# A change to a kernel

A Trainium2 kernel in raw Bass. Each change is traced through the code before it is run; then its result is given, and at the end why.

## The inputs

From the reference program:

~~~python
kernel_name = 'mk_dlrm_tower_d1_rec_r8_547c8e'
~~~

The reference program's inputs, by name, type and shape:

~~~text
r_bottom_output: float32 [512, 128]
ids: int32 [512, 26]
tbl_0: float32 [125000, 128]
tbl_1: float32 [1000, 128]
tbl_2: float32 [1000, 128]
tbl_3: float32 [12500, 128]
tbl_4: float32 [1000, 128]
tbl_5: float32 [12500, 128]
tbl_6: float32 [12500, 128]
tbl_7: float32 [12500, 128]
tbl_8: float32 [1250, 128]
tbl_9: float32 [12500, 128]
tbl_10: float32 [12500, 128]
tbl_11: float32 [12500, 128]
tbl_12: float32 [1250, 128]
tbl_13: float32 [1250, 128]
tbl_14: float32 [12500, 128]
tbl_15: float32 [1250, 128]
tbl_16: float32 [1000, 128]
tbl_17: float32 [1000, 128]
tbl_18: float32 [1000, 128]
tbl_19: float32 [1250, 128]
tbl_20: float32 [1000, 128]
tbl_21: float32 [1000, 128]
tbl_22: float32 [1250, 128]
tbl_23: float32 [1250, 128]
tbl_24: float32 [1000, 128]
tbl_25: float32 [1000, 128]
W_top1: float32 [479, 512]
b_top1: float32 [512]
W_top2: float32 [512, 256]
b_top2: float32 [256]
W_top3: float32 [256, 1]
~~~

## The kernel

This version passes the check below.

~~~python
from contextlib import ExitStack
import concourse.bass as bass
from concourse import mybir
F32 = mybir.dt.float32
F32R = mybir.dt.float32r
I32 = mybir.dt.int32
ALU = mybir.AluOpType
ACT = mybir.ActivationFunctionType
B = 512
D = 128
TABLES = 26
NF = TABLES + 1
LANES = 128
TILES = B // LANES
Q = 4
QP = 32
U = LANES // Q
LOOKED_UP = [1, 2, 4, 16, 17, 18, 20, 21, 24]
LOOK_FROM = [0, 0, 0, 0, 0, 0, 0, 0, 2]
NL = len(LOOKED_UP)
EARLY = LOOK_FROM.count(0)
GATHERED = [i for i in range(TABLES) if i not in LOOKED_UP]
ORDERED = GATHERED + LOOKED_UP[EARLY:] + LOOKED_UP[:EARLY]
SLOTS = [0] + [i + 1 for i in ORDERED]
NG = len(GATHERED) + NL - EARLY
GROUP = 4
def gathered(t):
    return len(GATHERED) + sum(first > t for first in LOOK_FROM)
GROUPS = [[range(a, min(a + GROUP, gathered(t) + 1)) for a in range(1, gathered(t) + 1, GROUP)]
          for t in range(TILES)]
ROWS = 1000
KP = 125
KC = ROWS // KP
HALF = KC // 2
DELTAS = NF // 2
ZG = 9
ZC = NF // ZG
ZK = ZG * DELTAS
H1, H2 = 512, 256
M1, M2 = H1 // 128, H2 // 128
GM = (Q - 1) * QP + NF
UNIT = 8
UNITS = U // UNIT
BANKS = 4
WARM_UP = 12
OH_RING, HL_RING, RAW_RING = 3, 2, 3
def slot_of(j):
    return 1 + ORDERED.index(LOOKED_UP[j])
def turns_until(t, g):
    return sum(len(GROUPS[x]) for x in range(t)) + g + 1
def work_order():
    turns = [("turn", t, g) for t in range(TILES) for g in range(len(GROUPS[t]))]
    order = []
    for j in range(EARLY):
        order += [("compare", j, 0), ("look", j, 0)]
        if j:
            order.append(turns.pop(0))
    order.append(turns.pop(0))
    def turn(t, leave):
        while turns and turns[0][1] <= t and sum(x[1] <= t for x in turns) > leave:
            order.append(turns.pop(0))
    for t in range(TILES):
        turn(t, 2)
        if t >= 2:
            order.append(("l2", t - 2, 0))
        turn(t, 1)
        if t >= 2:
            order.append(("l3", t - 2, 0))
        turn(t, 0)
        if t >= 2:
            order.append(("pairs", t - 1, 0))
        order.append(("gram", t, 0))
        if t == 0:
            turn(1, 0)
            order += [("compare", j, 0) for j in range(EARLY, NL)]
        if t == 1:
            order += [("look", j, 0) for j in range(EARLY, NL)]
            order.append(("pairs", t - 1, 0))
        order.append(("gram", t, 1))
        if t >= 1:
            order.append(("l1", t - 1, 0))
    t = TILES - 1
    return order + [("pairs", t, 0), ("l2", t - 1, 0), ("l1", t, 0), ("l3", t - 1, 0), ("l2", t, 0), ("l3", t, 0)]
ORDER = work_order()
BANKS_OF = {"compare": [], "look": [0], "pairs": [0], "l1": [0, 1], "l2": [0, 1], "l3": [0], "gram": []}
USES = [(step, i, p) for step, i, part in ORDER for p in BANKS_OF.get(step, [part])]
def bank(step, i, part=0):
    return USES.index((step, i, part)) % BANKS
def tower(nc, bottom, ids, ids_t, tables, w1, b1, w2, b2, w3, out):
    ctx = ExitStack()
    with ctx:
        def sb(name, shape, dt=F32):
            return ctx.enter_context(nc.sbuf_tensor(name, shape, dt))
        def sem(name):
            return ctx.enter_context(nc.semaphore(name))
        ids_sb = sb("ids_sb", [128, TILES * TABLES], I32)
        bot = sb("bot", [128, B])
        rows = sb("rows", [128, TILES, NG, D])
        emb = sb("emb", [128, TILES, LANES, QP])
        gram = sb("gram", [128, 2, NF, U])
        pairs = sb("pairs", [128, NF - 1 + DELTAS, QP])
        z = sb("z", [128, NF * DELTAS])
        zt = sb("zt", [ZK, 2, ZC, LANES])
        h1 = sb("h1", [128, 2, M1, LANES])
        h2 = sb("h2", [128, 2, M2, LANES])
        y = sb("y", [1, B])
        raw = sb("raw", [KP, RAW_RING, KC * D])
        hi = sb("hi", [KP, HL_RING, KC * D], F32R)
        lo = sb("lo", [KP, HL_RING, KC * D], F32R)
        ids_b = sb("ids_b", [KP, HL_RING, B], I32)
        ids_f = sb("ids_f", [KP, HL_RING, B])
        onehot = sb("onehot", [KP, OH_RING, HALF, B], F32R)
        first_i = sb("first_i", [KP, 1], I32)
        first_f = sb("first_f", [KP, 1])
        ident = sb("ident", [128, 128])
        w1z = sb("w1z", [ZK, ZC, H1])
        w1b = sb("w1b", [128, H1])
        w2_sb = sb("w2_sb", [128, M1, H2])
        w3_sb = sb("w3_sb", [128, M2])
        b1_sb = sb("b1_sb", [128, M1])
        b2_sb = sb("b2_sb", [128, M2])
        ring = ctx.enter_context(nc.psum_tensor("ring", [128, BANKS, 512], F32))
        gps = ctx.enter_context(nc.psum_tensor("gps", [128, 2, UNIT, 128], F32))
        ids_in = sem("ids_in")
        bot_in = sem("bot_in")
        w_in = sem("w_in")
        raw_in = [sem(f"raw_in{k}") for k in range(RAW_RING)]
        idb_in = [sem(f"idb_in{j}") for j in range(NL)]
        rows_in = [[sem(f"rows_in{t}_{g}") for g in range(len(GROUPS[t]))] for t in range(TILES)]
        out_done = sem("out_done")
        ident_set = sem("ident_set")
        blank_set = sem("blank_set")
        ones_set = sem("ones_set")
        pad_set = sem("pad_set")
        row_set = sem("row_set")
        row_ready = sem("row_ready")
        idf_ready = sem("idf_ready")
        hi_ready = sem("hi_ready")
        lo_ready = sem("lo_ready")
        oh_ready = sem("oh_ready")
        oh_used = sem("oh_used")
        turned = sem("turned")
        emb_look = sem("emb_look")
        emb_bot = sem("emb_bot")
        emb_turned = sem("emb_turned")
        gram_done = sem("gram_done")
        cut_act = sem("cut_act")
        cut_dve = sem("cut_dve")
        pairs_ready = sem("pairs_ready")
        z_ready = sem("z_ready")
        pairs_done = sem("pairs_done")
        zt_ready = sem("zt_ready")
        l1_done = sem("l1_done")
        h1_act = sem("h1_act")
        h1_dve = sem("h1_dve")
        l2_done = sem("l2_done")
        h2_act = sem("h2_act")
        h2_dve = sem("h2_dve")
        l3_done = sem("l3_done")
        y_ready = sem("y_ready")
        def emb_slots(t, first, count):
            return emb[:, t, :, first:first + count].rearrange("d p f -> d f p")
        block = ctx.enter_context(nc.Block())
        @block.sync
        def _(sp):
            sp.dma_start(ids_sb[:], ids.rearrange("(p t) f -> p (t f)", t=TILES)).then_inc(ids_in, 16)
            def load_ids(j):
                if j >= HL_RING:
                    sp.wait_ge(idf_ready, j - HL_RING + 1)
                row = ids_t[LOOKED_UP[j]:LOOKED_UP[j] + 1, :]
                sp.dma_start(ids_b[:, j % HL_RING, :], row.broadcast_to([KP, B])).then_inc(idb_in[j], 16)
            for j in range(NL):
                load_ids(j)
                if j >= RAW_RING:
                    sp.wait_ge(lo_ready, j - RAW_RING + 1)
                sp.dma_start(raw[:, j % RAW_RING, :], tables[LOOKED_UP[j]].rearrange("(p k) d -> p (k d)", k=KC)
                             ).then_inc(raw_in[j % RAW_RING], 16)
                if j == RAW_RING - 1:
                    sp.dma_start(bot[:], bottom).then_inc(bot_in, 16)
                    sp.dma_start(w1z[:], w1[0:ZC * ZK, :].rearrange("(c k) n -> k c n", c=ZC)).then_inc(w_in, 16)
                    sp.dma_start(w1b[:], w1[ZC * ZK:, :]).then_inc(w_in, 16)
                    sp.dma_start(w2_sb[:], w2.rearrange("(c k) n -> k c n", c=M1)).then_inc(w_in, 16)
                    sp.dma_start(w3_sb[:], w3).then_inc(w_in, 16)
                    sp.dma_start(b1_sb[:], b1).then_inc(w_in, 16)
                    sp.dma_start(b2_sb[:], b2).then_inc(w_in, 16)
            sp.wait_ge(y_ready, TILES)
            sp.dma_start(out.rearrange("b o -> o b"), y[:]).then_inc(out_done, 16)
            sp.wait_ge(out_done, 16)
        @block.gpsimd
        def _(pool):
            nc.gpsimd.iota(first_i[:], pattern=[[1, 1]], base=0, channel_multiplier=-KC).then_inc(row_set, 1)
            pool.wait_ge(row_set, 1)
            pool.wait_ge(ones_set, 1)
            nc.gpsimd.affine_select(out=ident[:], in_=ident[:], compare_op=ALU.is_equal, fill=0.0, base=0,
                                    pattern=[[-1, 128]], channel_multiplier=1).then_inc(ident_set, 1)
            pool.wait_ge(ident_set, 1)
            nc.gpsimd.memset(gram[QP * (Q - 1):, :, :, :], 0.0).then_inc(blank_set, 1)
            pool.wait_ge(ids_in, 16)
            for t in range(TILES):
                for g, slots in enumerate(GROUPS[t]):
                    for slot in slots:
                        table = ORDERED[slot - 1]
                        col = t * TABLES + table
                        nc.gpsimd.indirect_dma_start(
                            out=rows[:, t, slot - 1, :], out_offset=None, in_=tables[table],
                            in_offset=bass.IndirectOffsetOnAxis(ap=ids_sb[:, col:col + 1], axis=0),
                        ).then_inc(rows_in[t][g], 16)
        @block.scalar
        def _(act):
            def float_ids(j):
                act.wait_ge(idb_in[j], 16)
                if j >= HL_RING:
                    act.wait_ge(oh_ready, 2 * (j - HL_RING + 1))
                if j == 0:
                    act.wait_ge(row_ready, 1)
                nc.scalar.activation(ids_f[:, j % HL_RING, :], ids_b[:, j % HL_RING, :], ACT.Identity,
                                     bias=first_f[:]).then_inc(idf_ready, 1)
            def split(j):
                act.wait_ge(raw_in[j % RAW_RING], 16 * (j // RAW_RING + 1))
                if j >= HL_RING:
                    act.wait_ge(oh_used, 2 * (j - HL_RING + 1))
                nc.scalar.copy(hi[:, j % HL_RING, :], raw[:, j % RAW_RING, :]).then_inc(hi_ready, 1)
            for step, t, part in ORDER:
                if step == "compare":
                    if t == 0:
                        for j in range(HL_RING):
                            float_ids(j)
                            split(j)
                elif step == "look":
                    if t and t + 1 < NL:
                        float_ids(t + 1)
                        split(t + 1)
                    act.wait_ge(oh_used, 2 * (t + 1))
                    first = LOOK_FROM[t]
                    n = TILES - first
                    nc.scalar.copy(emb[:, first:, :, slot_of(t)],
                                   ring[:, bank(step, t), 0:n * LANES].rearrange("d (p t) -> d t p", t=n)
                                   ).then_inc(emb_look, 1)
                    if t == 1:
                        act.wait_ge(bot_in, 16)
                        nc.scalar.copy(emb[:, :, :, 0], bot[:].rearrange("d (p t) -> d t p", t=TILES)
                                       ).then_inc(emb_bot, 1)
                elif step == "turn":
                    act.wait_ge(turned, turns_until(t, part))
                    b = bank(step, t, part)
                    slots = GROUPS[t][part]
                    n = len(slots)
                    nc.scalar.copy(emb_slots(t, slots[0], n),
                                   ring[:, b, 0:n * LANES].rearrange("d (f p) -> d f p", f=n)
                                   ).then_inc(emb_turned, 1)
                elif step == "gram":
                    if t == 0:
                        act.wait_ge(blank_set, 1)
                    if t >= 2:
                        act.wait_ge(pairs_ready, 2 * (t - 1))
                    for n in range(part * UNITS // 2, (part + 1) * UNITS // 2):
                        act.wait_ge(gram_done, t * UNITS + n + 1)
                        for q in (2, 3):
                            ins = nc.scalar.copy(
                                gram[QP * q:min(QP * q + QP, GM), t % 2, :, UNIT * n:UNIT * n + UNIT].rearrange("g f u -> g u f"),
                                gps[QP * q:min(QP * q + QP, GM), n % 2, :, NF * q:NF * q + NF])
                        ins.then_inc(cut_act, 1)
                elif step == "pairs":
                    if t >= 2:
                        act.wait_ge(l1_done, 2 * (t - 1))
                    act.wait_ge(pairs_done, t + 1)
                    b = bank(step, t)
                    nc.scalar.copy(zt[:, t % 2, :, :], ring[0:ZK, b, 0:ZC * LANES].rearrange("k (c p) -> k c p", c=ZC)
                                   ).then_inc(zt_ready, 1)
                elif step == "l1":
                    if t == 0:
                        act.wait_ge(w_in, 16 * 6)
                    if t >= 2:
                        act.wait_ge(l2_done, M2 * (t - 1))
                    b = bank(step, t, 0)
                    act.wait_ge(l1_done, 2 * t + 1)
                    for m in range(M1 // 2):
                        nc.scalar.activation(h1[:, t % 2, m, :], ring[:, b, m * LANES:(m + 1) * LANES], ACT.Relu,
                                             bias=b1_sb[:, m:m + 1]).then_inc(h1_act, 1)
                elif step == "l2":
                    if t >= 2:
                        act.wait_ge(l3_done, t - 1)
                    b = bank(step, t)
                    act.wait_ge(l2_done, M2 * t + 1)
                    nc.scalar.activation(h2[:, t % 2, 0, :], ring[:, b, 0:LANES], ACT.Relu,
                                         bias=b2_sb[:, 0:1]).then_inc(h2_act, 1)
                elif step == "l3":
                    b = bank(step, t)
                    act.wait_ge(l3_done, t + 1)
                    nc.scalar.copy(y[0:1, :].rearrange("o (u q t) -> o q u t", q=Q, t=TILES)[:, :, :, t],
                                   ring[0:1, b, 0:LANES].rearrange("o (q u) -> o q u", q=Q)
                                   ).then_inc(y_ready, 1)
        @block.vector
        def _(dve):
            nc.vector.memset(ident[:], 1.0).then_inc(ones_set, 1)
            dve.wait_ge(row_set, 1)
            nc.vector.tensor_copy(first_f[:], first_i[:]).then_inc(row_ready, 1)
            nc.vector.memset(emb[:, :, :, NF:QP], 0.0).then_inc(pad_set, 1)
            for step, t, part in ORDER:
                if step == "compare":
                    dve.wait_ge(idf_ready, t + 1)
                    first = LOOK_FROM[t]
                    numbers = ids_f[:, t % HL_RING, :].rearrange("r (p t) -> r p t", t=TILES)[:, :, first:]
                    width = LANES * (TILES - first)
                    for half in range(2):
                        n = 2 * t + half
                        if n >= OH_RING:
                            dve.wait_ge(oh_used, n - OH_RING + 1)
                        for k in range(HALF):
                            chunk = HALF * half + k
                            out_k = onehot[:, n % OH_RING, k, 0:width].rearrange("r (p t) -> r p t", p=LANES)
                            ins = nc.vector.tensor_scalar(out_k, numbers,
                                                          float(chunk), None, ALU.is_equal)
                        ins.then_inc(oh_ready, 1)
                        if half == 0:
                            dve.wait_ge(hi_ready, t + 1)
                            if t >= HL_RING:
                                dve.wait_ge(oh_used, 2 * (t - HL_RING + 1))
                            nc.vector.tensor_tensor(lo[:, t % HL_RING, :], raw[:, t % RAW_RING, :],
                                                    hi[:, t % HL_RING, :].bitcast(F32),
                                                    ALU.subtract).then_inc(lo_ready, 1)
                elif step == "gram":
                    if t >= 2:
                        dve.wait_ge(pairs_ready, 2 * (t - 1))
                    for n in range(part * UNITS // 2, (part + 1) * UNITS // 2):
                        dve.wait_ge(gram_done, t * UNITS + n + 1)
                        for q in (0, 1):
                            ins = nc.vector.tensor_copy(
                                gram[QP * q:QP * q + QP, t % 2, :, UNIT * n:UNIT * n + UNIT].rearrange("g f u -> g u f"),
                                gps[QP * q:QP * q + QP, n % 2, :, NF * q:NF * q + NF])
                        ins.then_inc(cut_dve, 1)
                    if part == 0:
                        continue
                    dve.wait_ge(cut_dve, UNITS * (t + 1))
                    dve.wait_ge(cut_act, UNITS * (t + 1))
                    if t:
                        dve.wait_ge(z_ready, t)
                    nc.vector.transpose(pairs[:, 0:NF - 1, :], gram[:, t % 2, 1:NF, :]).then_inc(pairs_ready, 1)
                    nc.vector.transpose(pairs[:, NF - 1:, :], gram[:, t % 2, 0:DELTAS, :]).then_inc(pairs_ready, 1)
                    dve.wait_ge(pairs_ready, 2 * (t + 1))
                    if t:
                        dve.wait_ge(pairs_done, t)
                    start = pairs[:, 0, 0:1]
                    picked = bass.AP(start.tensor, start.offset, [list(start.ap[0]), [QP + 1, NF], [QP, DELTAS]])
                    nc.vector.tensor_copy(z[:].rearrange("p (g e) -> p g e", g=NF), picked).then_inc(z_ready, 1)
                elif step == "l1":
                    if t == 0:
                        dve.wait_ge(w_in, 16 * 6)
                    if t >= 2:
                        dve.wait_ge(l2_done, M2 * (t - 1))
                    b = bank(step, t, 1)
                    dve.wait_ge(l1_done, 2 * t + 2)
                    for n in range(M1 // 2):
                        m = M1 // 2 + n
                        nc.vector.tensor_scalar(h1[:, t % 2, m, :], ring[:, b, n * LANES:(n + 1) * LANES],
                                                b1_sb[:, m:m + 1], 0.0, ALU.add, ALU.max).then_inc(h1_dve, 1)
                elif step == "l2":
                    if t >= 2:
                        dve.wait_ge(l3_done, t - 1)
                    b = bank(step, t, 1)
                    dve.wait_ge(l2_done, M2 * t + 2)
                    nc.vector.tensor_scalar(h2[:, t % 2, 1, :], ring[:, b, 0:LANES],
                                            b2_sb[:, 1:2], 0.0, ALU.add, ALU.max).then_inc(h2_dve, 1)
        @block.tensor
        def _(pe):
            def wait_emptied(step, t, part=0):
                n = USES.index((step, t, part))
                if n < BANKS:
                    return
                was, i, g = USES[n - BANKS]
                if was == "look":
                    pe.wait_ge(emb_look, i + 1)
                elif was == "turn":
                    pe.wait_ge(emb_turned, turns_until(i, g))
                elif was == "pairs":
                    pe.wait_ge(zt_ready, i + 1)
                elif was == "l1":
                    pe.wait_ge(h1_dve if g else h1_act, M1 // 2 * (i + 1))
                elif was == "l2":
                    pe.wait_ge(h2_dve if g else h2_act, i + 1)
                elif was == "l3":
                    pe.wait_ge(y_ready, i + 1)
            pe.wait_ge(ident_set, 1)
            for n in range(WARM_UP):
                nc.tensor.matmul(gps[:, 0, 0, :], ident[:], ident[:], start=True, stop=True)
            for step, t, part in ORDER:
                b = bank(step, t, part) if step not in ("gram", "compare") else None
                if step == "look":
                    wait_emptied(step, t)
                    pe.wait_ge(hi_ready, t + 1)
                    width = LANES * (TILES - LOOK_FROM[t])
                    for half in range(2):
                        n = 2 * t + half
                        pe.wait_ge(oh_ready, n + 1)
                        for part_of in (hi, lo):
                            if part_of is lo and half == 0:
                                pe.wait_ge(lo_ready, t + 1)
                            for k in range(HALF):
                                chunk = HALF * half + k
                                mm = nc.tensor.matmul(ring[:, b, 0:width],
                                                      part_of[:, t % HL_RING, chunk * D:(chunk + 1) * D],
                                                      onehot[:, n % OH_RING, k, 0:width],
                                                      start=(chunk == 0 and part_of is hi),
                                                      stop=(chunk == KC - 1 and part_of is lo))
                        mm.then_inc(oh_used, 1)
                elif step == "turn":
                    wait_emptied(step, t, part)
                    slots = GROUPS[t][part]
                    pe.wait_ge(rows_in[t][part], 16 * len(slots))
                    for n, slot in enumerate(slots):
                        mm = nc.tensor.transpose(ring[:, b, n * LANES:(n + 1) * LANES], rows[:, t, slot - 1, :],
                                                 ident[:])
                    mm.then_inc(turned, 1)
                elif step == "gram":
                    if t == 0:
                        pe.wait_ge(emb_bot, 1)
                        pe.wait_ge(emb_look, EARLY)
                        pe.wait_ge(pad_set, 1)
                    if EARLY < NL and t == LOOK_FROM[-1]:
                        pe.wait_ge(emb_look, NL)
                    pe.wait_ge(emb_turned, turns_until(t, len(GROUPS[t]) - 1))
                    for n in range(part * UNITS // 2, (part + 1) * UNITS // 2):
                        unit = t * UNITS + n
                        if unit >= 2:
                            pe.wait_ge(cut_act, unit - 1)
                            pe.wait_ge(cut_dve, unit - 1)
                        for k in range(UNIT):
                            four = emb[:, t, Q * (UNIT * n + k):Q * (UNIT * n + k + 1), :]
                            mm = nc.tensor.matmul(gps[0:GM, n % 2, k, 0:Q * NF], four.rearrange("d q f -> d (q f)")[:, 0:GM],
                                                  four[:, :, 0:NF], start=True, stop=True)
                        mm.then_inc(gram_done, 1)
                elif step == "pairs":
                    wait_emptied(step, t)
                    pe.wait_ge(z_ready, t + 1)
                    for c in range(ZC):
                        mm = nc.tensor.transpose(ring[0:ZK, b, c * LANES:(c + 1) * LANES],
                                                 z[:, c * ZK:(c + 1) * ZK], ident[:])
                    mm.then_inc(pairs_done, 1)
                elif step == "l1":
                    if t == 0:
                        pe.wait_ge(w_in, 16 * 6)
                    pe.wait_ge(zt_ready, t + 1)
                    for m in range(M1):
                        half, n = divmod(m, M1 // 2)
                        if n == 0:
                            wait_emptied(step, t, half)
                        o = ring[:, bank(step, t, half), n * LANES:(n + 1) * LANES]
                        nc.tensor.matmul(o, w1b[:, m * 128:(m + 1) * 128], emb[:, t, :, 0].rearrange("d (u q) -> d q u", q=Q),
                                         start=True, stop=False)
                        for c in range(ZC):
                            mm = nc.tensor.matmul(o, w1z[:, c, m * 128:(m + 1) * 128], zt[:, t % 2, c, :],
                                                  start=False, stop=(c == ZC - 1))
                        if n:
                            mm.then_inc(l1_done, 1)
                elif step == "l2":
                    for m in range(M2):
                        wait_emptied(step, t, m)
                        o = ring[:, bank(step, t, m), 0:LANES]
                        for k in range(M1):
                            half, n = divmod(k, M1 // 2)
                            if m == 0:
                                pe.wait_ge(h1_dve if half else h1_act, M1 // 2 * t + n + 1)
                            mm = nc.tensor.matmul(o, w2_sb[:, k, m * 128:(m + 1) * 128], h1[:, t % 2, k, :],
                                                  start=(k == 0), stop=(k == M1 - 1))
                        mm.then_inc(l2_done, 1)
                elif step == "l3":
                    wait_emptied(step, t)
                    for k in range(M2):
                        pe.wait_ge(h2_dve if k % 2 else h2_act, t + 1)
                        mm = nc.tensor.matmul(ring[0:1, b, 0:LANES], w3_sb[:, k:k + 1], h2[:, t % 2, k, :],
                                              start=(k == 0), stop=(k == M2 - 1))
                    mm.then_inc(l3_done, 1)
def pair_rows():
    rows = []
    for g in range(NF):
        for delta in range(1, DELTAS + 1):
            i, j = sorted((SLOTS[g], SLOTS[(g + delta) % NF]))
            rows.append(i * (2 * NF - i - 1) // 2 + j - i - 1)
    return rows
def kernel(**inputs):
    import numpy as np
    import concourse.bacc as bacc
    from concourse.bass_utils import run_bass_kernel_spmd
    nc = bacc.Bacc("TRN2", target_bir_lowering=False, num_devices=1)
    arrays = {}
    def given(name, array):
        array = np.ascontiguousarray(array)
        arrays[name] = array
        return nc.dram_tensor(name, array.shape, mybir.dt.from_np(array.dtype), kind="ExternalInput").ap()
    w1 = np.asarray(inputs["W_top1"])
    order = pair_rows() + list(range(NF * DELTAS, w1.shape[0]))
    ids = np.asarray(inputs["ids"])
    bottom_d = given("bottom_t", np.asarray(inputs["r_bottom_output"]).T)
    ids_d = given("ids", ids)
    ids_t_d = given("ids_t", ids.T)
    tables_d = [given(f"tbl_{i}", inputs[f"tbl_{i}"]) for i in range(TABLES)]
    w1_d = given("w1", w1[order])
    b1_d = given("b1", np.asarray(inputs["b_top1"]).reshape(M1, 128).T)
    w2_d = given("w2", inputs["W_top2"])
    b2_d = given("b2", np.asarray(inputs["b_top2"]).reshape(M2, 128).T)
    w3_d = given("w3", np.asarray(inputs["W_top3"]).reshape(M2, 128).T)
    out_d = nc.dram_tensor("out", (B, 1), F32, kind="ExternalOutput").ap()
    tower(nc, bottom_d, ids_d, ids_t_d, tables_d, w1_d, b1_d, w2_d, b2_d, w3_d, out_d)
    return run_bass_kernel_spmd(nc, [arrays], core_ids=[0]).results[0]["out"]
~~~

## The check

Each version is built for the chip and then run in the instruction-level simulator with its race detector on. The run must end, and the outputs must be finite and agree with the reference within bounds. A version can fail by a data race, a semaphore race, a deadlock, NaN or inf, wrong values, a read of memory that it has not written, or a refusal by the build. The simulator fills memory that was never written with NaN and refuses most reads of bytes that still belong to an earlier tile. The race detector takes semaphore waits and drains, with what follows from them, as order. Queue order serves between TensorE's matmuls and transposes, except in the row-tile case below; on another engine it does not order a compute instruction's write after an earlier compute instruction's read, whatever the distance. It also counts as data races, when nothing orders them, two engines on one PSUM bank and 32-partition quadrant, reads included; two matmuls from different row tiles of one tiling mode into one bank and quadrant; and two Pool instructions in which different Q7 cores both read or both write the same 16 partitions, the cores being counted from each operand's start partition. A wait on an engine's compute instruction covers its earlier compute instructions. Most reads of SBUF or PSUM bytes last written under another tensor's name are refused, padding included.

## Change 1, to the kernel above

~~~diff
--- before.py
+++ after.py
@@ -15,8 +15,8 @@
 Q = 4
 QP = 32
 U = LANES // Q
-LOOKED_UP = [1, 2, 4, 16, 17, 18, 20, 21, 24]
-LOOK_FROM = [0, 0, 0, 0, 0, 0, 0, 0, 2]
+LOOKED_UP = [1, 2, 4, 16, 17, 18, 20, 21, 24, 25]
+LOOK_FROM = [0, 0, 0, 0, 0, 2, 2, 2, 2, 2]
 NL = len(LOOKED_UP)
 EARLY = LOOK_FROM.count(0)
 GATHERED = [i for i in range(TABLES) if i not in LOOKED_UP]
~~~

### Trace

1. The diff has two lines. `LOOKED_UP` gains table 25 (NL 9 to 10). `LOOK_FROM` becomes five 0s and five 2s, so EARLY goes 8 to 5. Touched through constants: GATHERED, ORDERED, SLOTS, NG, GROUPS, `rows`, `idb_in`, `rows_in`, the ORDER list, the ring banks through USES, and every count on `oh_used`, `idf_ready`, `emb_look`.

2. Constants. GATHERED has 16 tables and NG = 16+10-5 = 21. `gathered(t)` is 21 for t=0,1 and 16 for t=2,3. GROUPS has 6, 6, 4, 4 groups, 20 turns in all; the last group of t=0,1 holds slot 21 alone.

3. Space: does `rows` still fit? It is now 4·21·512 = 43008 B, 6144 B more. The sum in bytes per partition: 416+2048+43008+65536+6912+4992+1404+3072+4096+2048+2048 = 135580; raw, hi, lo, ids_b, ids_f, onehot add 12288+8192+8192+4096+4096+24576 = 197020; the rest adds 8+512+6144+2048+4096+32 = 209860. The Trainium skill's SBUF page gives about 208 KiB usable. That leaves about 3,000 B, ample for rounding of the few small tensors, so it fits.

4. ORDER by hand. Early loop: compare/look 0 to 4 with turns (0,0) to (0,3) in between, then turn (0,4). At t=0: turn (0,5), gram(0,0), then `turn(1,0)` pops all six t=1 turns, then `order += [("compare", j, 0) for j in range(EARLY, NL)]` puts compares 5,6,7,8,9 in a row, then gram(0,1). At t=1: gram(1,0), looks 5 to 9, pairs 0, gram(1,1), l1 0. Five compares now stand before their first look; formerly there was one.

5. Early data: does gram(0,0) see all its slots? `pe.wait_ge(emb_look, EARLY)` is 5, and turns 0 to 5 fill slots 1 to 21 for t=0. Slots 22 to 26 come from looks 0 to 4, slot 0 from `emb_bot`, which ACT sets at look 1. That is complete.

6. Can DVE get through compares 5 to 9? Compare 5 waits `idf_ready` >= 6. ACT raises it by `float_ids(t + 1)` under look 4, so that is met. Its n=10 and 11 wait `oh_used` >= 8 and 9; looks 0 to 4 give 10. `hi_ready` >= 6 comes from `split(5)` at look 4. Compare 5 finishes.

7. Compare 6 begins with `dve.wait_ge(idf_ready, t + 1)`, so 7. The seventh increment is `float_ids(6)`, called only in ACT's look 5 branch. ACT meets look 5 after gram(0,1) and gram(1,0). In gram(1,0) ACT waits `gram_done` >= 1·4+0+1 = 5, which is PE's unit 4.

8. PE's unit 4: `if unit >= 2:` waits `cut_act` and `cut_dve` >= 3. UNITS = 32/8 = 4, and gram(0,0) on DVE gives only `cut_dve` 2. The third increment is in DVE's gram(0,1), which stands after compares 5 to 9 in the DVE stream. Thus DVE (compare 6) waits on ACT (look 5), ACT on PE (unit 4), PE on DVE (gram(0,1)). The cycle is closed.

9. Does a second way round exist? Even with idf satisfied, n=13 would wait `oh_used` >= 11, whose increment is in PE's look 5, behind that same gram(1,0). A second cycle lies there. Formerly compare 8 needed at most 15 of 16 `oh_used` and `float_ids(8)` ran at look 7, so neither arose.

10. Anything earlier? Up to compare 6 the ring banks follow USES on all engines, `wait_emptied` uses the same list, and `rows_in` counts 16·len(slots). The onehot slot for n=10 is 1, last read at n=7, covered by `oh_used` >= 8. For `LOOK_FROM` 2 the widths are 256 in both compare and look. SP's `load_ids(6)` waits `idf_ready` 5, which is met. No race or illegal operand shows before the stall.

11. Weighing: the cycle of steps 7 and 8 rests on program order in each queue and on counts alone, so it holds on every schedule. The space margin is the only other doubt. The forecast is a deadlock with DVE stopped at compare 6.

Verdict before the run: it deadlocks (chance of passing: 2 in 100).

### Result

The version deadlocked.

~~~text
DeadlockException: Deadlock detected!
simulate(): machine quiescent with 41 timeline(s) still parked — deadlock:
  core 0 I-1024: parked on SemWait { wait: SyncWait { sync_type: semaphore, id: 154, ant_name: Some("cut_dve"), wait_mode: sem_ge_imm, wait_value: Some(3), wait_reg: None }, receive_overhead_ns: 29 }
  core 0 I-1489: parked on SemWait { wait: SyncWait { sync_type: semaphore, id: 96, ant_name: Some("barrier_Pool_Activation_PE_DVE_SP_gather"), wait_mode: sem_ge_imm, wait_value: Some(4), wait_reg: None }, receive_overhead_ns: 8 }
  core 0 I-415: parked on SemWait { wait: SyncWait { sync_type: semaphore, id: 152, ant_name: Some("gram_done"), wait_mode: sem_ge_imm, wait_value: Some(5), wait_reg: None }, receive_overhead_ns: 8 }
[cut]
~~~

## Trying a fix

Steps 7 and 8 found this: `cut_dve` 3 (I-1024) is PE's wait at unit 4, `gram_done` 5 (I-415) likely ACT's; DVE's line is cut. Step 9 names a second cycle. Each late compare must follow the preceding look, so compares move beside their looks, after gram(1,0).

~~~diff
--- before.py
+++ after.py
@@ -73,7 +73,6 @@
         if t == 0:
             turn(1, 0)
-            order += [("compare", j, 0) for j in range(EARLY, NL)]
         if t == 1:
-            order += [("look", j, 0) for j in range(EARLY, NL)]
+            order += [(step, j, 0) for j in range(EARLY, NL) for step in ("compare", "look")]
             order.append(("pairs", t - 1, 0))
         order.append(("gram", t, 1))
~~~

DVE now reaches gram(0,1) and gram(1,0) before compare 5, so unit 4 gets its counts. Compare 6 then finds `idf_ready` 7 from ACT's look 5, and its `oh_used` counts come from looks 4 and 5; compares 7 to 9 repeat the pattern. USES omits compares, so banks and space stay unchanged. Slots 17 to 21 are filled before gram(2,0) by `emb_look` 10. A fault hidden behind the stall is the remaining, small risk. Chance of passing: 92 in 100.

The patched version passed the check.

The run confirms that the deadlock is gone and that the build, values and race check hold; it was not run on a chip. The patch cures the fault and keeps both changed constants. It gives up compare 5's place before gram(0,1), more than needed: compare 5 waits on look 4, already passed there. Nor do compares 6 to 9 have to stand behind gram(1,0) on DVE: `cut_dve` 3 and 4, for which units 4 and 5 wait, are both raised in gram(0,1), so a place right after gram(0,1) is enough to break the cycle. With `cut_dve` below 3 DVE cannot have reached gram(1,0), so the printed wait for `gram_done` 5 is ACT's; DVE's own wait is not printed, and its place at compare 6 follows from the code. Alternating alone changes no engine's stream, since DVE skips "look" and PE skips "compare".

## Why change 1 failed

The deciding rule comes from the code: each engine's stream holds at an unmet wait, so a step may stand ahead of work its engine still owes only if none of its waits, for inputs or for freed ring slots, depends on that work. Formerly the batch held compare 8 alone, whose ids were floated at look 7 and whose `oh_used` need was 15 of 16. A chip would hang too, since these are real semaphore waits.

The trace in hindsight. The forecast before the first run was right, by the real cause: steps 7 and 8 decided it.

The second cycle in step 9, n=13 needing `oh_used` 11, is real in the code but sits behind the first; the patched version has neither, because compare 6 now stands after gram(0,1) on DVE. The patched version keeps both constants and passes, which settles the space doubt and bears out that no race or wrong value stood behind the stall.

To carry over. When a change lengthens or moves a batch of steps in a shared work order, check for each batched step which step of another engine issues its input or frees its ring slot, and whether that step depends, through queue order and waits, on work that the batch's own engine does only after the batched step.
